# Splitting the upright product reductions between GpSimd and VectorE, with a new reduction schedule

A Trainium2 kernel in raw Bass, reviewed for correctness before it was run.

## The reference

~~~python
import numpy as np
import jax
import jax.numpy as jnp
def _softmax(x, axis=-1):
    return jax.nn.softmax(x, axis=axis)
def _gelu(x):
    return jax.nn.gelu(x, approximate=True)
def _silu(x):
    return jax.nn.silu(x)
def _sigmoid(x):
    return jax.nn.sigmoid(x)
def _layernorm(x, axis=-1, eps=1e-05):
    m = jnp.mean(x, axis=axis, keepdims=True)
    v = jnp.var(x, axis=axis, keepdims=True)
    return (x - m) / jnp.sqrt(v + eps)
def _scatter_add(tgt, idx, src, axis=0):
    return tgt.at[idx].add(src)
def _segment_sum(src, seg, n):
    return jax.ops.segment_sum(src, seg, n)
kernel_name = 'mk_dlrm_tower_d1_rec_r8_17b2c2'
def setup_inputs(seed: int=0):
    np.random.seed(seed)
    _w = jnp.asarray
    def _rec_inputs():
        import jax
        import jax.numpy as jnp
        _tk = jax.random.key(seed)
        dense_ctx = jax.random.normal(jax.random.fold_in(_tk, 190), (2048, 16), jnp.float32)
        ids = jnp.stack([jax.random.randint(jax.random.fold_in(_tk, 200 + f), (2048,), 0, v, jnp.int32) for f, v in enumerate([1000, 125000, 12500, 1250, 12500, 125000, 1000, 12500, 125000, 1000, 1000, 1250, 12500, 12500, 1250, 1000, 1250, 12500, 1250, 12500, 1000, 1000, 1000, 12500, 1250, 1250, 1250, 1000, 1250, 1000, 1000, 1000])], axis=1)
        tbl_0 = 0.05 * jax.random.normal(jax.random.fold_in(_tk, 500 + 0), (1000, 64), jnp.float32)
        tbl_1 = 0.05 * jax.random.normal(jax.random.fold_in(_tk, 500 + 1), (125000, 64), jnp.float32)
        tbl_2 = 0.05 * jax.random.normal(jax.random.fold_in(_tk, 500 + 2), (12500, 64), jnp.float32)
        tbl_3 = 0.05 * jax.random.normal(jax.random.fold_in(_tk, 500 + 3), (1250, 64), jnp.float32)
        tbl_4 = 0.05 * jax.random.normal(jax.random.fold_in(_tk, 500 + 4), (12500, 64), jnp.float32)
        tbl_5 = 0.05 * jax.random.normal(jax.random.fold_in(_tk, 500 + 5), (125000, 64), jnp.float32)
        tbl_6 = 0.05 * jax.random.normal(jax.random.fold_in(_tk, 500 + 6), (1000, 64), jnp.float32)
        tbl_7 = 0.05 * jax.random.normal(jax.random.fold_in(_tk, 500 + 7), (12500, 64), jnp.float32)
        tbl_8 = 0.05 * jax.random.normal(jax.random.fold_in(_tk, 500 + 8), (125000, 64), jnp.float32)
        tbl_9 = 0.05 * jax.random.normal(jax.random.fold_in(_tk, 500 + 9), (1000, 64), jnp.float32)
        tbl_10 = 0.05 * jax.random.normal(jax.random.fold_in(_tk, 500 + 10), (1000, 64), jnp.float32)
        tbl_11 = 0.05 * jax.random.normal(jax.random.fold_in(_tk, 500 + 11), (1250, 64), jnp.float32)
        tbl_12 = 0.05 * jax.random.normal(jax.random.fold_in(_tk, 500 + 12), (12500, 64), jnp.float32)
        tbl_13 = 0.05 * jax.random.normal(jax.random.fold_in(_tk, 500 + 13), (12500, 64), jnp.float32)
        tbl_14 = 0.05 * jax.random.normal(jax.random.fold_in(_tk, 500 + 14), (1250, 64), jnp.float32)
        tbl_15 = 0.05 * jax.random.normal(jax.random.fold_in(_tk, 500 + 15), (1000, 64), jnp.float32)
        tbl_16 = 0.05 * jax.random.normal(jax.random.fold_in(_tk, 500 + 16), (1250, 64), jnp.float32)
        tbl_17 = 0.05 * jax.random.normal(jax.random.fold_in(_tk, 500 + 17), (12500, 64), jnp.float32)
        tbl_18 = 0.05 * jax.random.normal(jax.random.fold_in(_tk, 500 + 18), (1250, 64), jnp.float32)
        tbl_19 = 0.05 * jax.random.normal(jax.random.fold_in(_tk, 500 + 19), (12500, 64), jnp.float32)
        tbl_20 = 0.05 * jax.random.normal(jax.random.fold_in(_tk, 500 + 20), (1000, 64), jnp.float32)
        tbl_21 = 0.05 * jax.random.normal(jax.random.fold_in(_tk, 500 + 21), (1000, 64), jnp.float32)
        tbl_22 = 0.05 * jax.random.normal(jax.random.fold_in(_tk, 500 + 22), (1000, 64), jnp.float32)
        tbl_23 = 0.05 * jax.random.normal(jax.random.fold_in(_tk, 500 + 23), (12500, 64), jnp.float32)
        tbl_24 = 0.05 * jax.random.normal(jax.random.fold_in(_tk, 500 + 24), (1250, 64), jnp.float32)
        tbl_25 = 0.05 * jax.random.normal(jax.random.fold_in(_tk, 500 + 25), (1250, 64), jnp.float32)
        tbl_26 = 0.05 * jax.random.normal(jax.random.fold_in(_tk, 500 + 26), (1250, 64), jnp.float32)
        tbl_27 = 0.05 * jax.random.normal(jax.random.fold_in(_tk, 500 + 27), (1000, 64), jnp.float32)
        tbl_28 = 0.05 * jax.random.normal(jax.random.fold_in(_tk, 500 + 28), (1250, 64), jnp.float32)
        tbl_29 = 0.05 * jax.random.normal(jax.random.fold_in(_tk, 500 + 29), (1000, 64), jnp.float32)
        tbl_30 = 0.05 * jax.random.normal(jax.random.fold_in(_tk, 500 + 30), (1000, 64), jnp.float32)
        tbl_31 = 0.05 * jax.random.normal(jax.random.fold_in(_tk, 500 + 31), (1000, 64), jnp.float32)
        _rk = jax.random.fold_in(_tk, 7)
        W_top1 = 0.0441942 * jax.random.normal(jax.random.fold_in(_tk, 801), (512, 512), jnp.float32)
        W_top2 = 0.0441942 * jax.random.normal(jax.random.fold_in(_tk, 802), (512, 256), jnp.float32)
        W_top3 = 0.0625 * jax.random.normal(jax.random.fold_in(_tk, 803), (256, 1), jnp.float32)
        b_top1 = jnp.zeros((512,), jnp.float32)
        b_top2 = jnp.zeros((256,), jnp.float32)
        return (dense_ctx, ids, tbl_0, tbl_1, tbl_2, tbl_3, tbl_4, tbl_5, tbl_6, tbl_7, tbl_8, tbl_9, tbl_10, tbl_11, tbl_12, tbl_13, tbl_14, tbl_15, tbl_16, tbl_17, tbl_18, tbl_19, tbl_20, tbl_21, tbl_22, tbl_23, tbl_24, tbl_25, tbl_26, tbl_27, tbl_28, tbl_29, tbl_30, tbl_31, W_top1, b_top1, W_top2, b_top2, W_top3)
    dense_ctx, ids, tbl_0, tbl_1, tbl_2, tbl_3, tbl_4, tbl_5, tbl_6, tbl_7, tbl_8, tbl_9, tbl_10, tbl_11, tbl_12, tbl_13, tbl_14, tbl_15, tbl_16, tbl_17, tbl_18, tbl_19, tbl_20, tbl_21, tbl_22, tbl_23, tbl_24, tbl_25, tbl_26, tbl_27, tbl_28, tbl_29, tbl_30, tbl_31, W_top1, b_top1, W_top2, b_top2, W_top3 = _rec_inputs()
    def _L0_rec_setup():
        import jax, jax.numpy as jnp
        import numpy as np
        B = 256
        NUM_FIELDS = 32
        EMBED = 64
        P = NUM_FIELDS * (NUM_FIELDS - 1) // 2
        _ROW, _COL = np.triu_indices(NUM_FIELDS, k=1)
        ROW_IDX = jnp.asarray(_ROW, dtype=jnp.int32)
        COL_IDX = jnp.asarray(_COL, dtype=jnp.int32)
        key = jax.random.key(seed)
        k1, k2 = jax.random.split(key)
        emb_inputs = jax.random.normal(k1, (B, NUM_FIELDS, EMBED), dtype=jnp.float32)
        fan_in = P * EMBED
        fan_out = EMBED
        std = float(np.sqrt(2.0 / (fan_in + fan_out)))
        kernel = jax.random.normal(k2, (EMBED, P, EMBED), dtype=jnp.float32) * std
        return {'emb_inputs': emb_inputs, 'kernel': kernel}
    _L0_rec_all = _L0_rec_setup()
    _L0_rec_in = {k: v for k, v in _L0_rec_all.items() if k in ('kernel',)}
    del _L0_rec_all
    return {'dense_ctx': dense_ctx, 'ids': ids, 'tbl_0': tbl_0, 'tbl_1': tbl_1, 'tbl_2': tbl_2, 'tbl_3': tbl_3, 'tbl_4': tbl_4, 'tbl_5': tbl_5, 'tbl_6': tbl_6, 'tbl_7': tbl_7, 'tbl_8': tbl_8, 'tbl_9': tbl_9, 'tbl_10': tbl_10, 'tbl_11': tbl_11, 'tbl_12': tbl_12, 'tbl_13': tbl_13, 'tbl_14': tbl_14, 'tbl_15': tbl_15, 'tbl_16': tbl_16, 'tbl_17': tbl_17, 'tbl_18': tbl_18, 'tbl_19': tbl_19, 'tbl_20': tbl_20, 'tbl_21': tbl_21, 'tbl_22': tbl_22, 'tbl_23': tbl_23, 'tbl_24': tbl_24, 'tbl_25': tbl_25, 'tbl_26': tbl_26, 'tbl_27': tbl_27, 'tbl_28': tbl_28, 'tbl_29': tbl_29, 'tbl_30': tbl_30, 'tbl_31': tbl_31, 'W_top1': W_top1, 'b_top1': b_top1, 'W_top2': W_top2, 'b_top2': b_top2, 'W_top3': W_top3, 'L0_rec_kernel': _L0_rec_in['kernel']}
def reference(dense_ctx, ids, tbl_0, tbl_1, tbl_2, tbl_3, tbl_4, tbl_5, tbl_6, tbl_7, tbl_8, tbl_9, tbl_10, tbl_11, tbl_12, tbl_13, tbl_14, tbl_15, tbl_16, tbl_17, tbl_18, tbl_19, tbl_20, tbl_21, tbl_22, tbl_23, tbl_24, tbl_25, tbl_26, tbl_27, tbl_28, tbl_29, tbl_30, tbl_31, W_top1, b_top1, W_top2, b_top2, W_top3, L0_rec_kernel):
    import jax
    import jax.numpy as jnp
    def _L0_rec_ref(emb_inputs, kernel):
        import jax, jax.numpy as jnp
        import numpy as np
        B = 256
        NUM_FIELDS = 32
        EMBED = 64
        P = NUM_FIELDS * (NUM_FIELDS - 1) // 2
        _ROW, _COL = np.triu_indices(NUM_FIELDS, k=1)
        ROW_IDX = jnp.asarray(_ROW, dtype=jnp.int32)
        COL_IDX = jnp.asarray(_COL, dtype=jnp.int32)
        p = emb_inputs[:, ROW_IDX]
        q = emb_inputs[:, COL_IDX]
        return jnp.einsum('bne,hne,bnh->bn', p, kernel, q)
    e = jnp.stack([tbl_0[ids[:, 0]], tbl_1[ids[:, 1]], tbl_2[ids[:, 2]], tbl_3[ids[:, 3]], tbl_4[ids[:, 4]], tbl_5[ids[:, 5]], tbl_6[ids[:, 6]], tbl_7[ids[:, 7]], tbl_8[ids[:, 8]], tbl_9[ids[:, 9]], tbl_10[ids[:, 10]], tbl_11[ids[:, 11]], tbl_12[ids[:, 12]], tbl_13[ids[:, 13]], tbl_14[ids[:, 14]], tbl_15[ids[:, 15]], tbl_16[ids[:, 16]], tbl_17[ids[:, 17]], tbl_18[ids[:, 18]], tbl_19[ids[:, 19]], tbl_20[ids[:, 20]], tbl_21[ids[:, 21]], tbl_22[ids[:, 22]], tbl_23[ids[:, 23]], tbl_24[ids[:, 24]], tbl_25[ids[:, 25]], tbl_26[ids[:, 26]], tbl_27[ids[:, 27]], tbl_28[ids[:, 28]], tbl_29[ids[:, 29]], tbl_30[ids[:, 30]], tbl_31[ids[:, 31]]], axis=1)
    z = _L0_rec_ref(e, L0_rec_kernel)
    z = z.reshape(z.shape[0], -1)
    h = jnp.concatenate([z, dense_ctx], axis=1)
    h = jnp.maximum(h @ W_top1 + b_top1, 0.0)
    h = jnp.maximum(h @ W_top2 + b_top2, 0.0)
    y = h @ W_top3
    return y
_drawn_inputs = setup_inputs
def setup_inputs(seed=0):
    import zlib
    import numpy as np
    out = dict(_drawn_inputs(seed))
    spreads = {'b_top1': (0.0, 0.1), 'b_top2': (0.0, 0.1)}
    factors = {'tbl_0': 8.0,
     'tbl_1': 8.0,
     'tbl_2': 8.0,
     'tbl_3': 8.0,
     'tbl_4': 8.0,
     'tbl_5': 8.0,
     'tbl_6': 8.0,
     'tbl_7': 8.0,
     'tbl_8': 8.0,
     'tbl_9': 8.0,
     'tbl_10': 8.0,
     'tbl_11': 8.0,
     'tbl_12': 8.0,
     'tbl_13': 8.0,
     'tbl_14': 8.0,
     'tbl_15': 8.0,
     'tbl_16': 8.0,
     'tbl_17': 8.0,
     'tbl_18': 8.0,
     'tbl_19': 8.0,
     'tbl_20': 8.0,
     'tbl_21': 8.0,
     'tbl_22': 8.0,
     'tbl_23': 8.0,
     'tbl_24': 8.0,
     'tbl_25': 8.0,
     'tbl_26': 8.0,
     'tbl_27': 8.0,
     'tbl_28': 8.0,
     'tbl_29': 8.0,
     'tbl_30': 8.0,
     'tbl_31': 8.0,
     'L0_rec_kernel': 8.0}
    for name, (base, spread) in spreads.items():
        noise = np.random.default_rng([zlib.crc32(name.encode()), seed]).standard_normal(out[name].shape)
        drawn = base * np.exp(spread * noise) if base else spread * noise
        out[name] = jnp.asarray(drawn.astype(out[name].dtype))
    for name, factor in factors.items():
        out[name] = (out[name] * factor).astype(out[name].dtype)
    return out
~~~

## The kernel before

This version passed the check below.

~~~python
from contextlib import ExitStack
import concourse.bass as bass
from concourse import mybir
ALU = mybir.AluOpType
ACT = mybir.ActivationFunctionType
AX_X = mybir.AxisListType.X
F32 = mybir.dt.float32
I32 = mybir.dt.int32
U32 = mybir.dt.uint32
P = 128
BANK = 512
GF = 8
GS = GF // 2
T_RING = 3
SHARED_RING = 6
TURNED_RING = 8
BURST = 4
SUM_LAG = 5
LAST_SUM_LAG = 3
QUAD = 32
ORDER = ("first second",
         "turned0 cross0 cross0 turned0 first second",
         "turned0 cross1 turned1 cross0 cross0 turned1 cross1 turned0 first second",
         "cross0 cross1 turned2 cross0 turned1 turned2 cross0 cross1 turned2 cross0 turned1 turned2 first second")
PAUSE_AFTER = 4
EVAC_LEAD_0 = 3
EVAC_LEAD = 1
DVE_SHARE = {"cross": 6, "first": 8, "second": 8}
LAST_SHARE = {30: 9, 31: 11}
K_LEAD = 3
MIXED_CROSS = (0, 1, 3)
TR_STEP = (-4, -1, 2, 15)
Z_STEP = 3
MLP_STEP = {("l1", 0): (1, 9), ("l1", 1): (1, 18), ("l1", 2): (1, 23), ("l1", 3): (2, 6),
            ("l2", 0): (2, 10), ("l2", 1): (2, 18), ("l3", 0): (2, 22)}
LAST_STEP = {("l1", 0): (1, 10), ("l1", 1): (1, 13), ("l1", 2): (1, 18), ("l1", 3): (1, 20),
             ("l2", 0): (1, 21), ("l2", 1): (1, 27), ("l3", 0): (1, 28)}
def plan(fields):
    slots = []
    for h in range(fields // GF):
        f = [GF * h + x for x in range(GF)]
        n = 0
        for word in ORDER[h].split():
            if word[:-1] in ("cross", "turned"):
                kind, g, a = word[:-1], int(word[-1]), n // h
                new, old = f[2 * a:2 * a + 2], [GF * g + x for x in range(GF)]
                n += 1
                if kind == "cross":
                    slots.append(((kind, g, h, a), [[(new[x], j) for j in old] for x in (0, 1)]))
                else:
                    slots.append(((kind, g, h, a), [[(i, j) for i in old[x::2] for j in new] for x in (0, 1)]))
            elif word == "first":
                slots.append(((word, h, h, GS - 1), [[(i, j) for i in (f[x], f[x + 2]) for j in f[4:8]] for x in (0, 1)]))
            else:
                slots.append(((word, h, h, GS - 1),
                              [[(f[i + 4 * k], f[j + 4 * k]) for k in (0, 1) for i, j in ((2, 1), (0, 2), (0, 3))],
                               [(f[i + 4 * k], f[j + 4 * k]) for k in (0, 1) for i, j in ((1, 0), (3, 1), (3, 2))]]))
    return slots
def bank_of(kind, x):
    return 1 - x if kind == "second" else x
def placed(kind, halves):
    return halves[1] + halves[0] if kind == "second" else halves[0] + halves[1]
def runs(pairs):
    out = []
    for m, (i, _) in enumerate(pairs):
        if out and out[-1][0] == i:
            out[-1][2] += 1
        else:
            out.append([i, m, 1])
    return out
def z_columns(slots, dense):
    turned = [s for s, ((kind, *_), _) in enumerate(slots) if kind == "turned"]
    rest = QUAD - 2 * len(turned)
    pieces = [2 * P + QUAD * q + 2 * len(turned) + x for q in range(2 * P // QUAD) for x in range(rest)]
    dense_at, pieces = pieces[:dense], pieces[dense:]
    cross = [s for s, ((kind, *_), _) in enumerate(slots) if kind == "cross"]
    mixed = [cross[n] for n in MIXED_CROSS]
    at, columns = 0, []
    for s, ((kind, *_), halves) in enumerate(slots):
        n = len(halves[0]) + len(halves[1])
        if kind == "turned":
            k = turned.index(s)
            columns.append([2 * P + q % 2 * P + q // 2 * QUAD + 2 * k + j for q in range(n // 2) for j in (0, 1)])
        elif s in mixed:
            columns.append(pieces[:n])
            pieces = pieces[n:]
        else:
            columns.append(list(range(at, at + n)))
            at += n
    assert at == 2 * P and not pieces
    return columns, dense_at
def dlrm_tower(nc, dense, ids, tables, W1, b1, W2, b2, W3, KT, out):
    B, DC = dense.shape
    NF = len(tables)
    D = tables[0].shape[1]
    H1, H2 = W2.shape
    TILES = B // P
    NP = NF * (NF - 1) // 2
    GROUPS = NF // GF
    KC = W1.shape[0] // P
    M1, M2 = H1 // P, H2 // P
    SLOTS = plan(NF)
    NS = len(SLOTS)
    SIZE = [len(halves[0]) + len(halves[1]) for _, halves in SLOTS]
    K_AT = [sum(SIZE[:s]) for s in range(NS)]
    UPRIGHT = [s for s in range(NS) if SLOTS[s][0][0] != "turned"]
    TURNED = [s for s in range(NS) if SLOTS[s][0][0] == "turned"]
    Z_COLUMNS, DENSE_AT = z_columns(SLOTS, DC)
    ZB = KC - 2
    assert sum(SIZE) == NP and NP + DC == KC * P and KC == 4 and 2 * D == P and TILES % 2 == 0
    assert sorted(sum(Z_COLUMNS, DENSE_AT)) == list(range(KC * P))
    REST = QUAD - 2 * len(TURNED)
    assert len(TURNED) % BURST == 0 and DC % REST == 0 and len(UPRIGHT) % 2 == 0 and SHARED_RING % 2 == 0
    MIXED = [n for n, s in enumerate(UPRIGHT) if Z_COLUMNS[s][0] >= ZB * P]
    LAST_MIXED = max(MIXED, default=-1)
    FIRST_BLOCK = 1 + max(n for n, s in enumerate(UPRIGHT) if Z_COLUMNS[s][0] < P)
    STEPS = TILES * NS
    first_right = [min(s for s, (k, _) in enumerate(SLOTS) if k[2] == g) for g in range(GROUPS)]
    first_own = [min(s for s, (k, _) in enumerate(SLOTS) if k[1] == k[2] == g) for g in range(GROUPS)]
    pairs = [{(min(x), max(x)) for half in halves for x in half} for _, halves in SLOTS]
    assert len(set().union(*pairs)) == NP
    last_right = [max(s for s, (k, _) in enumerate(SLOTS) if k[2] == g) for g in range(GROUPS)]
    MLPS = [(0,)] + [(2 * x - 1, 2 * x) for x in range(1, TILES // 2)] + [(TILES - 1,)]
    MLP_OF = {t: x for x, tiles in enumerate(MLPS) for t in tiles}
    REDUCES = [[tuple(UPRIGHT[n:n + 2]) for n in range(0, len(UPRIGHT), 2)] for t in range(TILES)]
    REDUCES[-1][-1:] = [(s,) for s in UPRIGHT[-2:]]
    def reduces_of(n):
        t, n = divmod(n, len(UPRIGHT))
        return sum(map(len, REDUCES[:t])) + sum(UPRIGHT.index(some[0]) < n for some in (REDUCES[t] if t < TILES else []))
    upright_at = {(t, s): len(UPRIGHT) * t + n for t in range(TILES) for n, s in enumerate(UPRIGHT)}
    turned_at = {(t, s): len(TURNED) * t + n for t in range(TILES) for n, s in enumerate(TURNED)}
    bursts = len(TURNED) // BURST
    burst_at = {NS * t + TURNED[BURST * n + BURST - 1] + (LAST_SUM_LAG if t == TILES - 1 else SUM_LAG): (t, n)
                for t in range(TILES) for n in range(bursts)}
    assert len(burst_at) == TILES * bursts
    evac_at = {NS * t + TURNED[-1] + SUM_LAG: t for t in range(TILES - 1)}
    STACKS = GROUPS * GS
    UNITS = [[range(0, GS), *(range(x, x + 1) for x in range(GS, STACKS))]]
    UNITS += [[range(GS * g, GS * g + GS) for g in range(GROUPS)]] * (TILES - 1)
    def unit_of(t, stack):
        return next(n for n, unit in enumerate(UNITS[t]) if stack in unit)
    uses = []
    for n, unit in enumerate(UNITS[0]):
        g, a = unit[0] // GS, unit[0] % GS
        uses.append((first_right[g] + g * a - 1, "tr", 0, n))
    for t in range(1, TILES):
        for g in range(GROUPS):
            uses.append((NS * t + TR_STEP[g], "tr", t, g))
    for t in range(TILES - 1):
        uses.append((NS * (t + 1) + Z_STEP, "z", t, 0))
    for x, tiles in enumerate(MLPS[:-1]):
        for (what, m), at in (LAST_STEP if tiles[-1] == TILES - 2 else MLP_STEP).items():
            uses.append((NS * (tiles[-1] + at[0]) + at[1], what, x, m))
    uses.sort(key=lambda x: x[0])
    ordinal = {use[1:]: n for n, use in enumerate(uses)}
    for x, tiles in enumerate(MLPS[:-1]):
        order = [ordinal["z", t, 0] for t in tiles] + [ordinal["l1", x, m] for m in range(M1)]
        order += [ordinal["l2", x, m] for m in range(M2)] + [ordinal["l3", x, 0]]
        assert order == sorted(order) and (x == 0 or ordinal["l2", x - 1, M2 - 1] < ordinal["l1", x, 0])
    uses_at = {}
    for n, (at, *use) in enumerate(uses):
        uses_at.setdefault(at, []).append((n, *use))
    ctx = ExitStack()
    with ctx:
        def sb(name, shape, dt):
            return ctx.enter_context(nc.sbuf_tensor(name, shape, dt))
        def sem(name):
            return ctx.enter_context(nc.semaphore(name))
        kst = sb("kst", [P, NP * D // 2], F32)
        E = sb("E", [P, 2, NF, D], F32)
        eT = sb("eT", [P, 2, NF // 2, P], F32)
        prod = sb("prod", [P, SHARED_RING, 2 * BANK], F32)
        prod_t = sb("prod_t", [P, TURNED_RING, 2 * BANK], F32)
        z = sb("z", [P, 2, KC * P], F32)
        zT = sb("zT", [P, 2, KC, 2 * P], F32)
        h1T = sb("h1T", [P, M1, 2 * P], F32)
        h2T = sb("h2T", [P, M2, 2 * P], F32)
        w1 = sb("w1", [P, KC, H1], F32)
        w2 = sb("w2", [P, M1, H2], F32)
        w3 = sb("w3", [P, M2], F32)
        b1c = sb("b1c", [P, M1], F32)
        b2c = sb("b2c", [P, M2], F32)
        ident = sb("ident", [P, P], F32)
        ones = sb("ones", [P, 2 * QUAD - 2], F32)
        idx = sb("idx", [P, TILES, NF], I32)
        y = sb("y", [1, 2, 2 * P], F32)
        pause = sb("pause", [P, BANK], F32)
        T = ctx.enter_context(nc.psum_tensor("T", [P, T_RING, 2 * BANK], F32))
        psE = ctx.enter_context(nc.psum_tensor("psE", [P, BANK], F32))
        psZ = ctx.enter_context(nc.psum_tensor("psZ", [P, BANK], F32))
        idx_first = sem("idx_first")
        idx_rest = sem("idx_rest")
        gathered_0 = [sem(f"gathered_0_{x}") for x in range(STACKS)]
        gathered = [[sem(f"gathered{u}_{g}") for g in range(GROUPS)] for u in range(2)]
        dense_in = [sem(f"dense_in{u}") for u in range(2)]
        weights_in = sem("weights_in")
        k_in = [sem(f"k_in{s}") for s in range(NS)]
        ident_0 = sem("ident_0")
        ident_1 = sem("ident_1")
        z_zero = sem("z_zero")
        ones_0 = sem("ones_0")
        ones_1 = sem("ones_1")
        paused = sem("paused")
        bank_full = sem("bank_full")
        bank_free = sem("bank_free")
        t_ready = sem("t_ready")
        mult_done = sem("mult_done")
        dve_reduced = sem("dve_reduced")
        act_reduced = sem("act_reduced")
        summed = sem("summed")
        z_block_out = sem("z_block_out")
        tail_pe = sem("tail_pe")
        tail_act = sem("tail_act")
        tail_dve = sem("tail_dve")
        y_out = [sem(f"y_out{u}") for u in range(2)]
        def share(t, s):
            return LAST_SHARE.get(s, DVE_SHARE[SLOTS[s][0][0]]) if t == TILES - 1 else DVE_SHARE[SLOTS[s][0][0]]
        ends = [T[:, (STEPS - 3 + x) % T_RING, BANK * y:BANK * y + P] for x in range(3) for y in (0, 1)]
        Z_OUT, L1_OUT = (ends[0], ends[4]), (psE[:, 0:P], ends[1], ends[2], ends[3])
        L2_OUT, L3_OUT = (ends[5], psZ[:, 0:P]), ends[0]
        LAST_ZT = (len(MLPS) - 1) % 2
        def k_cols(s):
            return slice(K_AT[s] * D // 2, (K_AT[s] + SIZE[s]) * D // 2)
        def place(t, s):
            return prod[:, upright_at[t, s] % SHARED_RING, :]
        def place_turned(t, s):
            return prod_t[:, turned_at[t, s] % TURNED_RING, :]
        def s_ring(t, s):
            return (NS * t + s) % T_RING
        block = ctx.enter_context(nc.Block())
        @block.sync
        def _(sp):
            def load_k(s):
                sp.dma_start(kst[:, k_cols(s)], KT[:, k_cols(s)]).then_inc(k_in[s], 16)
            def load_dense(t):
                to = z[:, t % 2, ZB * P:ZB * P + DC // REST * QUAD].rearrange("p (q c) -> p q c", c=QUAD)[:, :, QUAD - REST:QUAD]
                sp.dma_start(to, dense[bass.ts(t, P), :].rearrange("p (q c) -> p q c", c=REST)).then_inc(dense_in[t % 2], 16)
            def store_y(x):
                start, size = MLPS[x][0] * P, len(MLPS[x]) * P
                sp.dma_start(out[:, start:start + size], y[:, x % 2, 0:size]).then_inc(y_out[x % 2], 16)
            sp.dma_start(idx[:, 0, :], ids[0:P, :]).then_inc(idx_first, 16)
            for s in range(NS):
                stack = GS * SLOTS[s][0][2] + SLOTS[s][0][3] - K_LEAD
                if SLOTS[s][0][2] > 0 and (stack < 0 or SLOTS[s][0][2:] != SLOTS[s - 1][0][2:]):
                    sp.wait_ge(gathered_0[max(0, stack)], 16 * 2)
                load_k(s)
                if s == first_own[1]:
                    sp.dma_start(idx[:, 1:TILES, :], ids[P:B, :].rearrange("(t p) f -> p t f", p=P)).then_inc(idx_rest, 16)
            sp.wait_ge(z_zero, 1)
            load_dense(0)
            load_dense(1)
            sp.wait_ge(gathered_0[STACKS - 1], 16 * 2)
            sp.dma_start(w1[:, :, :], W1.rearrange("(k p) m -> p k m", p=P)).then_inc(weights_in, 16)
            sp.dma_start(w2[:, :, :], W2.rearrange("(k p) m -> p k m", p=P)).then_inc(weights_in, 16)
            sp.dma_start(w3[:, :], W3).then_inc(weights_in, 16)
            sp.dma_start(b1c[:, :], b1).then_inc(weights_in, 16)
            sp.dma_start(b2c[:, :], b2).then_inc(weights_in, 16)
            for t in range(TILES):
                if t >= 1 and t + 1 < TILES:
                    sp.wait_ge(summed, bursts * t)
                    load_dense(t + 1)
                for x, tiles in enumerate(MLPS[:-1]):
                    if ordinal["l3", x, 0] < ordinal.get(("z", t, 0), len(uses)) and (
                            t == 0 or ordinal["l3", x, 0] >= ordinal["z", t - 1, 0]):
                        sp.wait_ge(bank_free, ordinal["l3", x, 0] + 1)
                        store_y(x)
            sp.wait_ge(tail_act, 6)
            store_y(len(MLPS) - 1)
            for u in range(2):
                sp.wait_ge(y_out[u], 16 * len(MLPS[u::2]))
        @block.gpsimd
        def _(pool):
            def gather(t, f):
                u, g = t % 2, f // GF
                if t == 0 and f == 0:
                    pool.wait_ge(idx_first, 16)
                if t == 1 and f == 0:
                    pool.wait_ge(idx_rest, 16)
                if t >= 1 and NS * (t - 1) + f > 0:
                    pool.wait_ge(mult_done, NS * (t - 1) + f)
                nc.gpsimd.indirect_dma_start(
                    out=E[:, u, f, :], out_offset=None, in_=tables[f],
                    in_offset=bass.IndirectOffsetOnAxis(ap=idx[:, t, f:f + 1].bitcast(U32), axis=0),
                ).then_inc(gathered[u][g] if t else gathered_0[f // 2], 16)
            def keep_apart(n):
                if n > 0:
                    pool.wait_ge(paused, n)
                nc.gpsimd.memset(pause[:, :], 0.0).then_inc(paused, 1)
            nc.gpsimd.memset(ident[:, :], 0.0).then_inc(ident_0, 1)
            nc.gpsimd.memset(z[:, :, ZB * P:KC * P], 0.0).then_inc(z_zero, 1)
            for f in range(GF):
                gather(0, f)
                if f % PAUSE_AFTER == PAUSE_AFTER - 1:
                    keep_apart(f // PAUSE_AFTER)
            pool.wait_ge(ident_0, 1)
            nc.gpsimd.affine_select(out=ident[:, :], in_=ident[:, :], compare_op=ALU.not_equal, fill=1.0,
                                    base=0, pattern=[[-1, P]], channel_multiplier=1).then_inc(ident_1, 1)
            for f in range(GF, NF):
                gather(0, f)
                if f % PAUSE_AFTER == PAUSE_AFTER - 1:
                    keep_apart(f // PAUSE_AFTER)
            for t in range(1, TILES):
                for f in range(NF):
                    gather(t, f)
        @block.scalar
        def _(act):
            def evacuate(n, what, x, m):
                act.wait_ge(bank_full, n + 1)
                if what == "tr":
                    unit = UNITS[x][m]
                    last = nc.scalar.activation(eT[:, x % 2, unit[0]:unit[-1] + 1, :],
                                                psE[:, 0:len(unit) * P].rearrange("p (a b) -> p a b", b=P), ACT.Copy)
                elif what == "z":
                    at = MLPS[MLP_OF[x]].index(x) * P
                    last = nc.scalar.activation(zT[:, MLP_OF[x] % 2, 0:ZB, at:at + P], psE[:, 0:ZB * P].rearrange("p (k b) -> p k b", b=P), ACT.Copy)
                else:
                    size = len(MLPS[x]) * P
                    if what == "l1":
                        last = nc.scalar.activation(h1T[:, m, 0:size], psE[:, 0:size], ACT.Relu, bias=b1c[:, m:m + 1])
                    elif what == "l2":
                        last = nc.scalar.activation(h2T[:, m, 0:size], psE[:, 0:size], ACT.Relu, bias=b2c[:, m:m + 1])
                    else:
                        if x >= 2:
                            act.wait_ge(y_out[x % 2], 16 * (x // 2))
                        last = nc.scalar.activation(y[:, x % 2, 0:size], psE[0:1, 0:size], ACT.Copy)
                last.then_inc(bank_free, 1)
            def evacuate_block(t):
                at = MLPS[MLP_OF[t]].index(t) * P
                act.wait_ge(summed, bursts * (t + 1))
                nc.scalar.activation(zT[:, MLP_OF[t] % 2, ZB:KC, at:at + P], psZ[:, 0:2 * P].rearrange("p (k b) -> p k b", b=P), ACT.Copy).then_inc(z_block_out, 1)
            def reduce(t, s):
                act.wait_ge(mult_done, NS * t + s + 1)
                if t == 0 and s == UPRIGHT[0]:
                    act.wait_ge(z_zero, 1)
                if s == UPRIGHT[0] and t >= 2:
                    act.wait_ge(bank_full, ordinal["z", t - 2, 0] + 1)
                    act.wait_ge(summed, bursts * (t - 1))
                for m in range(share(t, s), SIZE[s]):
                    x = place(t, s)[:, m * D:(m + 1) * D]
                    last = nc.scalar.activation(x, x, ACT.Copy, accum_out=z[:, t % 2, Z_COLUMNS[s][m]:Z_COLUMNS[s][m] + 1])
                last.then_inc(act_reduced, 1)
            evacs_at = {}
            for at, some in uses_at.items():
                lead = EVAC_LEAD_0 if at < NS else EVAC_LEAD
                evacs_at.setdefault(max(-1, at - lead), []).extend(some)
            first_layer = True
            for n, *use in evacs_at.get(-1, []):
                evacuate(n, *use)
            for t in range(TILES):
                for s in range(NS):
                    if NS * t + s in evac_at:
                        evacuate_block(evac_at[NS * t + s])
                    for n, what, x, m in evacs_at.get(NS * t + s, []):
                        if what == "l1" and first_layer:
                            act.wait_ge(weights_in, 5 * 16)
                            first_layer = False
                        evacuate(n, what, x, m)
                    if (t, s) in upright_at:
                        reduce(t, s)
                    if (t, s) == (TILES - 1, NS - 3):
                        act.wait_ge(tail_pe, 1)
                        nc.scalar.activation(zT[:, LAST_ZT, 0, 0:P], Z_OUT[0], ACT.Copy).then_inc(tail_act, 1)
                        evacuate_block(TILES - 1)
            act.wait_ge(tail_pe, 2)
            nc.scalar.activation(zT[:, LAST_ZT, 1, 0:P], Z_OUT[1], ACT.Copy).then_inc(tail_act, 1)
            for m in (0, 2):
                act.wait_ge(tail_pe, 3 + m)
                nc.scalar.activation(h1T[:, m, 0:P], L1_OUT[m], ACT.Relu, bias=b1c[:, m:m + 1]).then_inc(tail_act, 1)
            act.wait_ge(tail_pe, 3 + M1)
            nc.scalar.activation(h2T[:, 0, 0:P], L2_OUT[0], ACT.Relu, bias=b2c[:, 0:1]).then_inc(tail_act, 1)
            act.wait_ge(tail_pe, 3 + M1 + M2)
            act.wait_ge(y_out[LAST_ZT], 16 * ((len(MLPS) - 1) // 2))
            nc.scalar.activation(y[:, LAST_ZT, 0:P], L3_OUT[0:1], ACT.Copy).then_inc(tail_act, 1)
        @block.vector
        def _(dve):
            def multiply(t, s):
                (kind, g, h, a), _ = SLOTS[s]
                u = t % 2
                dve.wait_ge(t_ready, NS * t + s + 1)
                if kind == "turned":
                    if t == 0 or s == first_right[h] or SLOTS[s - 1][0][0] != "turned":
                        dve.wait_ge(bank_free, ordinal["tr", t, unit_of(t, GS * h + a)] + 1)
                    n = turned_at[t, s] - TURNED_RING
                    if n >= 0:
                        dve.wait_ge(summed, n // BURST + 1)
                    j = (GF * h) // 2 + a
                    nc.vector.tensor_tensor(place_turned(t, s).rearrange("p (q b) -> p q b", b=P),
                                            T[:, s_ring(t, s), :].rearrange("p (q b) -> p q b", b=P),
                                            eT[:, u, j:j + 1, :].broadcast_to([P, 2 * GS, P]), ALU.mult).then_inc(mult_done, 1)
                    return
                if s == first_own[h]:
                    if t == 0:
                        for x in range(GS * h, GS * h + GS):
                            dve.wait_ge(gathered_0[x], 16 * 2)
                    else:
                        dve.wait_ge(gathered[u][h], 16 * GF * ((t + 1) // 2))
                before = upright_at[t, s] - SHARED_RING + 1
                if before > 0:
                    dve.wait_ge(act_reduced, before)
                    dve.wait_ge(dve_reduced, reduces_of(before))
                p = place(t, s)[:, 0:SIZE[s] * D].rearrange("p (x m h) -> p x m h", x=2, h=D)
                ts = T[:, s_ring(t, s), :].rearrange("p (x m h) -> p x m h", x=2, h=D)
                right = E[:, u, GF * g:GF * g + GF, :]
                if kind == "cross":
                    last = nc.vector.tensor_tensor(p, ts, right.unsqueeze(1).broadcast_to([P, 2, GF, D]), ALU.mult)
                elif kind == "first":
                    rights = right[:, 4:8, :].rearrange("p f h -> p (f h)").unsqueeze(1).broadcast_to([P, 4, 4 * D])
                    last = nc.vector.tensor_tensor(place(t, s).rearrange("p (k m) -> p k m", k=4),
                                                   T[:, s_ring(t, s), :].rearrange("p (k m) -> p k m", k=4), rights, ALU.mult)
                else:
                    rights = bass.AP(right.tensor, right.offset, [list(right.ap[0]), [D, 2], [4 * D, 2], [1, 3 * D]])
                    last = nc.vector.tensor_tensor(p.rearrange("p x (k m) h -> p x k (m h)", k=2),
                                                   ts[:, :, 0:6, :].rearrange("p x (k m) h -> p x k (m h)", k=2), rights, ALU.mult)
                last.then_inc(mult_done, 1)
            def reduce(t, some):
                k, at = share(t, some[0]), Z_COLUMNS[some[0]][0]
                by = Z_COLUMNS[some[-1]][0] - at if len(some) > 1 else P
                for n, s in enumerate(some):
                    assert share(t, s) == k and Z_COLUMNS[s][:k] == list(range(at + n * by, at + n * by + k))
                dve.wait_ge(mult_done, NS * t + some[-1] + 1)
                ring = upright_at[t, some[0]] % SHARED_RING
                p = prod[:, ring:ring + len(some), 0:k * D].rearrange("p x (n h) -> p x n h", h=D)
                to = z[:, t % 2, at:at + k]
                nc.vector.tensor_reduce(bass.AP(to.tensor, to.offset, [list(to.ap[0]), [by, len(some)], [1, k]]), p, AX_X, ALU.add).then_inc(dve_reduced, 1)
            nc.vector.memset(ones[:, :], 0.0).then_inc(ones_0, 1)
            dve.wait_ge(ones_0, 1)
            for x in (0, 1):
                nc.vector.memset(ones[x * D:x * D + D, QUAD - 2 + x:QUAD - 1 + x], 1.0).then_inc(ones_1, 1)
            for at in range(STEPS + 1):
                t, s = at // NS, at % NS
                if at < STEPS:
                    multiply(t, s)
                    if t == 0 and s == UPRIGHT[0]:
                        dve.wait_ge(z_zero, 1)
                    if s == UPRIGHT[0] and t >= 2:
                        dve.wait_ge(bank_full, ordinal["z", t - 2, 0] + 1)
                        dve.wait_ge(summed, bursts * (t - 1))
                t, s = (at - 1) // NS, (at - 1) % NS
                for some in REDUCES[t] if at >= 1 else []:
                    if some[-1] == s:
                        reduce(t, some)
            def relu(o, x, bias):
                nc.vector.tensor_scalar(o, x, bias, 0.0, ALU.add, ALU.max).then_inc(tail_dve, 1)
            for m in (1, 3):
                dve.wait_ge(tail_pe, 3 + m)
                relu(h1T[:, m, 0:P], L1_OUT[m], b1c[:, m:m + 1])
            dve.wait_ge(tail_pe, 4 + M1)
            relu(h2T[:, 1, 0:P], L2_OUT[1], b2c[:, 1:2])
        @block.tensor
        def _(pe):
            def transpose_unit(t, n):
                unit = UNITS[t][n]
                if t > 0:
                    pe.wait_ge(gathered[t % 2][n], 16 * GF * ((t + 1) // 2))
                for at, x in enumerate(unit):
                    f = 2 * x
                    if t == 0:
                        pe.wait_ge(gathered_0[x], 16 * 2)
                    last = nc.tensor.transpose(psE[:, at * P:(at + 1) * P], E[:, t % 2, f:f + 2, :].rearrange("p f h -> p (f h)"), ident[:, :])
                last.then_inc(bank_full, 1)
            def transpose_z(t):
                pe.wait_ge(dve_reduced, reduces_of(len(UPRIGHT) * (t + 1)))
                pe.wait_ge(act_reduced, len(UPRIGHT) * (t + 1))
                for k in range(ZB):
                    last = nc.tensor.transpose(psE[:, k * P:(k + 1) * P], z[:, t % 2, k * P:(k + 1) * P], ident[:, :])
                return last
            def layer(o, w, src, blocks, part):
                for k in range(blocks)[part]:
                    last = nc.tensor.matmul(o, w(k), src[:, k, :], start=(k == 0), stop=(k == blocks - 1))
                return last
            def dense_layer(what, x, m, size, o, part=slice(None)):
                if what == "l1":
                    return layer(o, lambda k: w1[:, k, m * P:(m + 1) * P], zT[:, x % 2, :, 0:size], KC, part)
                if what == "l2":
                    return layer(o, lambda k: w2[:, k, m * P:(m + 1) * P], h1T[:, :, 0:size], M1, part)
                return layer(o[0:1], lambda k: w3[:, k:k + 1], h2T[:, :, 0:size], M2, part)
            def wait_inputs(what, x, m):
                if what == "l1" and m == 0:
                    if x == 0:
                        pe.wait_ge(weights_in, 5 * 16)
                    pe.wait_ge(z_block_out, MLPS[x][-1] + 1)
            def use_bank(n, what, x, m):
                if n > 0:
                    pe.wait_ge(bank_free, n)
                if what == "tr":
                    transpose_unit(x, m)
                elif what == "z":
                    transpose_z(x).then_inc(bank_full, 1)
                else:
                    wait_inputs(what, x, m)
                    size = len(MLPS[x]) * P
                    dense_layer(what, x, m, size, psE[:, 0:size]).then_inc(bank_full, 1)
            def products(t, s):
                (kind, g, h, a), halves = SLOTS[s]
                if t == 0:
                    pe.wait_ge(k_in[s], 16)
                if t == 0 or s == first_right[h]:
                    pe.wait_ge(bank_free, ordinal["tr", t, unit_of(t, GS * h + a)] + 1)
                if NS * t + s >= T_RING:
                    pe.wait_ge(mult_done, NS * t + s - T_RING + 1)
                at = K_AT[s] * D // 2
                if kind == "turned":
                    for m in range(GS):
                        for x in (0, 1):
                            rows = slice(x * D, x * D + D)
                            last = nc.tensor.matmul(T[:, s_ring(t, s), x * BANK + m * P:x * BANK + (m + 1) * P],
                                                    kst[rows, at + m * P:at + (m + 1) * P], eT[rows, t % 2, GS * g + m, :],
                                                    start=True, stop=True)
                    last.then_inc(t_ready, 1)
                    return
                parts = [runs(half) for half in halves]
                order = [(x, *part) for both in zip(*parts) for x, part in enumerate(both)]
                order += [(x, *part) for x in (0, 1) for part in parts[x][min(map(len, parts)):]]
                for x, i, m, w in order:
                    rows = slice(x * D, x * D + D)
                    assert i % 2 == x
                    bank = bank_of(kind, x) * BANK
                    last = nc.tensor.matmul(T[:, s_ring(t, s), bank + m * D:bank + (m + w) * D],
                                            eT[rows, t % 2, i // 2, :], kst[rows, at + m * D:at + (m + w) * D], start=True, stop=True)
                last.then_inc(t_ready, 1)
            def sum_burst(t, n):
                pe.wait_ge(mult_done, NS * t + TURNED[BURST * n + BURST - 1] + 1)
                if n == 0 and t == 0:
                    pe.wait_ge(ones_1, 2)
                if n == 0 and t > 0:
                    pe.wait_ge(z_block_out, t)
                if n == 0:
                    pe.wait_ge(dve_reduced, reduces_of(len(UPRIGHT) * t + LAST_MIXED + 1))
                    pe.wait_ge(act_reduced, len(UPRIGHT) * t + LAST_MIXED + 1)
                    pe.wait_ge(dense_in[t % 2], 16 * (t // 2 + 1))
                    for k in (0, 1):
                        nc.tensor.matmul(psZ[:, k * P:(k + 1) * P], z[:, t % 2, (ZB + k) * P:(ZB + k + 1) * P], ident[:, :],
                                         is_transpose=True, start=(k == 0), stop=False)
                for k in range(BURST * n, BURST * n + BURST):
                    p = place_turned(t, TURNED[k])
                    for c in range(P // QUAD):
                        last = nc.tensor.matmul(psZ[c * QUAD:(c + 1) * QUAD, 0:2 * P], ones[:, QUAD - 2 - 2 * k:2 * QUAD - 2 - 2 * k],
                                                p[:, 2 * c * P:(2 * c + 2) * P], start=False, stop=(k == len(TURNED) - 1))
                last.then_inc(summed, 1)
            pe.wait_ge(ident_1, 1)
            for n, *use in uses_at.get(-1, []):
                use_bank(n, *use)
            for at in range(STEPS):
                products(at // NS, at % NS)
                for n, *use in uses_at.get(at, []):
                    use_bank(n, *use)
                if at in burst_at and at < STEPS - 1:
                    sum_burst(*burst_at[at])
            def transpose_last(k, slots):
                pe.wait_ge(dve_reduced, reduces_of(len(UPRIGHT) * (TILES - 1) + slots))
                pe.wait_ge(act_reduced, len(UPRIGHT) * (TILES - 1) + slots)
                nc.tensor.transpose(Z_OUT[k], z[:, (TILES - 1) % 2, k * P:(k + 1) * P], ident[:, :]).then_inc(tail_pe, 1)
            def last_l1(m, k):
                return nc.tensor.matmul(L1_OUT[m], w1[:, k, m * P:(m + 1) * P], zT[:, LAST_ZT, k, 0:P], start=(k == 2), stop=(k == 1))
            pe.wait_ge(mult_done, STEPS - 2)
            transpose_last(0, FIRST_BLOCK)
            for at in range(STEPS - 1, STEPS + LAST_SUM_LAG):
                if at in burst_at:
                    sum_burst(*burst_at[at])
            pe.wait_ge(bank_free, len(uses))
            pe.wait_ge(z_block_out, TILES)
            for m in range(M1):
                if m == 2:
                    pe.wait_ge(mult_done, STEPS - 1)
                for k in (2, 3):
                    last_l1(m, k)
            pe.wait_ge(tail_act, 1)
            for m in range(M1):
                last_l1(m, 0)
            pe.wait_ge(mult_done, STEPS)
            transpose_last(1, len(UPRIGHT))
            pe.wait_ge(tail_act, 2)
            for m in range(M1):
                last_l1(m, 1).then_inc(tail_pe, 1)
            for k in range(M1):
                if k % 2:
                    pe.wait_ge(tail_dve, k // 2 + 1)
                else:
                    pe.wait_ge(tail_act, 3 + k // 2)
                for m in range(M2):
                    last = nc.tensor.matmul(L2_OUT[m], w2[:, k, m * P:(m + 1) * P], h1T[:, k, 0:P], start=(k == 0), stop=(k == M1 - 1))
                    if k == M1 - 1:
                        last.then_inc(tail_pe, 1)
            for k in range(M2):
                if k:
                    pe.wait_ge(tail_dve, 3)
                else:
                    pe.wait_ge(tail_act, 5)
                last = nc.tensor.matmul(L3_OUT[0:1], w3[:, k:k + 1], h2T[:, k, 0:P], start=(k == 0), stop=(k == M2 - 1))
            last.then_inc(tail_pe, 1)
def kernel(**inputs):
    import numpy as np
    import concourse.bacc as bacc
    from concourse.bass_utils import run_bass_kernel_spmd
    nc = bacc.Bacc("TRN2", target_bir_lowering=False, num_devices=1)
    arrays = {}
    def given(name, a):
        a = np.ascontiguousarray(a)
        arrays[name] = a
        return nc.dram_tensor(name, a.shape, mybir.dt.from_np(a.dtype), kind="ExternalInput").ap()
    fields = inputs["ids"].shape[1]
    args = [given(n, inputs[n]) for n in ("dense_ctx", "ids")]
    args.append([given(f"tbl_{f}", inputs[f"tbl_{f}"]) for f in range(fields)])
    def number(i, j):
        i, j = min(i, j), max(i, j)
        return i * (fields - 1) - i * (i - 1) // 2 + j - i - 1
    slots = plan(fields)
    W1 = np.asarray(inputs["W_top1"])
    pairs = W1.shape[0] - inputs["dense_ctx"].shape[1]
    columns, dense_at = z_columns(slots, W1.shape[0] - pairs)
    W1z = np.empty_like(W1)
    for s, ((kind, *_), halves) in enumerate(slots):
        W1z[columns[s]] = W1[[number(i, j) for i, j in placed(kind, halves)]]
    W1z[dense_at] = W1[pairs:]
    args += [given("W_top1", W1z), given("b_top1", np.asarray(inputs["b_top1"]).reshape(-1, P).T),
             given("W_top2", inputs["W_top2"]), given("b_top2", np.asarray(inputs["b_top2"]).reshape(-1, P).T),
             given("W_top3", np.asarray(inputs["W_top3"]).reshape(-1, P).T)]
    k = np.asarray(inputs["L0_rec_kernel"])
    rows = [np.concatenate([k[:, number(i, j), :].T if i < j else k[:, number(i, j), :]
                            for _, halves in slots for i, j in halves[x]], axis=1) for x in (0, 1)]
    args.append(given("K_T", np.concatenate(rows, axis=0)))
    batch = inputs["ids"].shape[0]
    out = nc.dram_tensor("y_out_dram", (1, batch), F32, kind="ExternalOutput").ap()
    dlrm_tower(nc, *args, out)
    r = run_bass_kernel_spmd(nc, [arrays], core_ids=[0])
    return r.results[0]["y_out_dram"].reshape(batch, 1)
~~~

## The change

VectorE's `tensor_reduce` over 64-wide products runs at one element per cycle, so for selected slot pairs GpSimd first adds the upper 32 columns of each product onto the lower 32, in place. VectorE then reduces only 32 columns. To give GpSimd time, the reduce of a halved pair is issued `HALF_LAG` steps after the pair's last multiply instead of one. The set of halved pairs differs for the first, middle and last batch tiles, and VectorE takes a slightly larger share of some cross slots.

~~~diff
--- before.py
+++ after.py
@@ -25,8 +25,13 @@
 PAUSE_AFTER = 4
 EVAC_LEAD_0 = 3
 EVAC_LEAD = 1
 DVE_SHARE = {"cross": 6, "first": 8, "second": 8}
+HALVED_SHARE = {9: 7, 11: 7, 21: 7, 24: 7}
+HALVED = (11, 14, 19, 24, 27)
+HALVED_0 = (19, 24, 27)
+HALVED_LAST = (4, 7, 11, 14, 17, 19, 24, 27)
+HALF_LAG = 3
 LAST_SHARE = {30: 9, 31: 11}
 K_LEAD = 3
 MIXED_CROSS = (0, 1, 3)
 TR_STEP = (-4, -1, 2, 15)
@@ -123,8 +128,17 @@
     MLPS = [(0,)] + [(2 * x - 1, 2 * x) for x in range(1, TILES // 2)] + [(TILES - 1,)]
     MLP_OF = {t: x for x, tiles in enumerate(MLPS) for t in tiles}
     REDUCES = [[tuple(UPRIGHT[n:n + 2]) for n in range(0, len(UPRIGHT), 2)] for t in range(TILES)]
     REDUCES[-1][-1:] = [(s,) for s in UPRIGHT[-2:]]
+    def halved(t):
+        return HALVED_0 if t == 0 else HALVED_LAST if t == TILES - 1 else HALVED
+    def halves_of(t, s):
+        return sum(len(halved(x)) for x in range(t)) + halved(t).index(s) + 1
+    reduce_at, steps = {}, 0
+    for t in range(TILES):
+        for some in REDUCES[t]:
+            steps = max(steps, NS * t + some[-1] + (HALF_LAG if some[-1] in halved(t) else 1))
+            reduce_at.setdefault(steps, []).append((t, some))
     def reduces_of(n):
         t, n = divmod(n, len(UPRIGHT))
         return sum(map(len, REDUCES[:t])) + sum(UPRIGHT.index(some[0]) < n for some in (REDUCES[t] if t < TILES else []))
     upright_at = {(t, s): len(UPRIGHT) * t + n for t in range(TILES) for n, s in enumerate(UPRIGHT)}
@@ -204,8 +218,9 @@
         bank_full = sem("bank_full")
         bank_free = sem("bank_free")
         t_ready = sem("t_ready")
         mult_done = sem("mult_done")
+        half_done = sem("half_done")
         dve_reduced = sem("dve_reduced")
         act_reduced = sem("act_reduced")
         summed = sem("summed")
         z_block_out = sem("z_block_out")
@@ -213,9 +228,11 @@
         tail_act = sem("tail_act")
         tail_dve = sem("tail_dve")
         y_out = [sem(f"y_out{u}") for u in range(2)]
         def share(t, s):
-            return LAST_SHARE.get(s, DVE_SHARE[SLOTS[s][0][0]]) if t == TILES - 1 else DVE_SHARE[SLOTS[s][0][0]]
+            if t == TILES - 1 and s in LAST_SHARE:
+                return LAST_SHARE[s]
+            return HALVED_SHARE.get(s, DVE_SHARE[SLOTS[s][0][0]])
         ends = [T[:, (STEPS - 3 + x) % T_RING, BANK * y:BANK * y + P] for x in range(3) for y in (0, 1)]
         Z_OUT, L1_OUT = (ends[0], ends[4]), (psE[:, 0:P], ends[1], ends[2], ends[3])
         L2_OUT, L3_OUT = (ends[5], psZ[:, 0:P]), ends[0]
         LAST_ZT = (len(MLPS) - 1) % 2
@@ -281,8 +298,13 @@
                 nc.gpsimd.indirect_dma_start(
                     out=E[:, u, f, :], out_offset=None, in_=tables[f],
                     in_offset=bass.IndirectOffsetOnAxis(ap=idx[:, t, f:f + 1].bitcast(U32), axis=0),
                 ).then_inc(gathered[u][g] if t else gathered_0[f // 2], 16)
+            def halve(t, some):
+                k, ring = share(t, some[0]), upright_at[t, some[0]] % SHARED_RING
+                pool.wait_ge(mult_done, NS * t + some[-1] + 1)
+                p = prod[:, ring:ring + len(some), 0:k * D].rearrange("p x (n h) -> p x n h", h=D)
+                nc.gpsimd.tensor_tensor(p[:, :, :, 0:D // 2], p[:, :, :, 0:D // 2], p[:, :, :, D // 2:D], ALU.add).then_inc(half_done, 1)
             def keep_apart(n):
                 if n > 0:
                     pool.wait_ge(paused, n)
                 nc.gpsimd.memset(pause[:, :], 0.0).then_inc(paused, 1)
@@ -298,11 +320,15 @@
             for f in range(GF, NF):
                 gather(0, f)
                 if f % PAUSE_AFTER == PAUSE_AFTER - 1:
                     keep_apart(f // PAUSE_AFTER)
-            for t in range(1, TILES):
+            for t in range(1, TILES + 1):
                 for f in range(NF):
-                    gather(t, f)
+                    if t < TILES:
+                        gather(t, f)
+                    for some in REDUCES[t - 1]:
+                        if some[-1] == f - 1 and some[-1] in halved(t - 1):
+                            halve(t - 1, some)
         @block.scalar
         def _(act):
             def evacuate(n, what, x, m):
                 act.wait_ge(bank_full, n + 1)
@@ -416,11 +442,15 @@
                 k, at = share(t, some[0]), Z_COLUMNS[some[0]][0]
                 by = Z_COLUMNS[some[-1]][0] - at if len(some) > 1 else P
                 for n, s in enumerate(some):
                     assert share(t, s) == k and Z_COLUMNS[s][:k] == list(range(at + n * by, at + n * by + k))
-                dve.wait_ge(mult_done, NS * t + some[-1] + 1)
                 ring = upright_at[t, some[0]] % SHARED_RING
                 p = prod[:, ring:ring + len(some), 0:k * D].rearrange("p x (n h) -> p x n h", h=D)
+                if some[-1] in halved(t):
+                    dve.wait_ge(half_done, halves_of(t, some[-1]))
+                    p = p[:, :, :, 0:D // 2]
+                else:
+                    dve.wait_ge(mult_done, NS * t + some[-1] + 1)
                 to = z[:, t % 2, at:at + k]
                 nc.vector.tensor_reduce(bass.AP(to.tensor, to.offset, [list(to.ap[0]), [by, len(some)], [1, k]]), p, AX_X, ALU.add).then_inc(dve_reduced, 1)
             nc.vector.memset(ones[:, :], 0.0).then_inc(ones_0, 1)
             dve.wait_ge(ones_0, 1)
@@ -434,12 +464,10 @@
                         dve.wait_ge(z_zero, 1)
                     if s == UPRIGHT[0] and t >= 2:
                         dve.wait_ge(bank_full, ordinal["z", t - 2, 0] + 1)
                         dve.wait_ge(summed, bursts * (t - 1))
-                t, s = (at - 1) // NS, (at - 1) % NS
-                for some in REDUCES[t] if at >= 1 else []:
-                    if some[-1] == s:
-                        reduce(t, some)
+                for t, some in reduce_at.get(at, []):
+                    reduce(t, some)
             def relu(o, x, bias):
                 nc.vector.tensor_scalar(o, x, bias, 0.0, ALU.add, ALU.max).then_inc(tail_dve, 1)
             for m in (1, 3):
                 dve.wait_ge(tail_pe, 3 + m)
~~~

## The check

The check is the build for the chip, then a run in the instruction-level simulator with its race detector on. The run must end, and the outputs must be finite and agree with the reference within bounds. The ways it can end:

A. it passes
B. a data race: two accesses to the same memory (SBUF, PSUM or DRAM) that nothing orders, a PSUM bank conflict among them
C. a semaphore race: a wait that different increments can meet, or an increment or clear that is not ordered with a wait and can change what the wait sees
D. deadlock or hang: instructions wait on each other for ever, whether the build finds the cycle, the simulator stops, or the run times out
E. NaN or inf turns up in an output or on the way
F. wrong values: finite, but they differ from the reference by more than the check allows
G. a read of memory that was never written or still holds another tile's data, or an access out of bounds
H. the build refuses the kernel: no space, an operand or instruction that the hardware rules do not allow, or a check of the builder such as low-precision accumulation
I. the chip stops the program with an error

## The review, before the run

The plan gives NS = 32 and TILES = 16. `TURNED` is 2, 5, 8, 10, 13, 15, 20, 22, 23, 26, 28, 29. The upright pairs are (0,1), (3,4), (6,7), (9,11), (12,14), (16,17), (18,19), (21,24), (25,27), (30,31).

**Halving in `prod`.**
- GpSimd waits `mult_done` for the pair's last slot before it reads and writes columns 0 to k*D.
- ACT works in place only on columns from `share` upward, so the two are disjoint.
- VectorE waits `half_done` before reducing. A later multiply into that slot follows this wait on the same queue and also waits `dve_reduced`. No race found.
- The add reads and writes only each partition's own data, in fp32. The operand has three free dims, as the existing multiplies do.

**`half_done` counts.** GpSimd is the only incrementer and works in `REDUCES` order. `halves_of` counts in the same order. Every halved slot is at most 27, so `some[-1] == f - 1` is met for some f up to 31. The extra trip t = 16 covers the last tile.

**Shares and columns.** Slots 9 and 11, and 21 and 24, are each raised to 7 together. The pieces of mixed slot 11 come in runs of 8, so the contiguity assert holds. ACT uses the same `share`.

**Product ring against delayed reduces.** Middle-tile reduces fall at steps 2, 5, 8, 14, 17, 18, 22, 27, 30, 32. The multiplies that need them come later: slot 18 needs the step-14 reduce, slot 21 the step-17 one, slot 30 the step-22 one. The next tile's slots 0 and 3 need steps 27 and 30. The last tile moves pairs (3,4), (6,7) and (16,17) to 7, 10 and 20, before slots 12, 16 and 25. VectorE never waits on its own future reduce.

**PE waits on `dve_reduced`.** `transpose_z` runs after products of step 3 of the next tile, and the last reduce is at step 0 there, so it is safe.

`sum_burst(t, 0)` waits for `reduces_of(len(UPRIGHT) * t + LAST_MIXED + 1)`. The mixed cross slots are 3, 4 and 11, and slot 11 has upright index 7, so `LAST_MIXED` is 7. The wait therefore covers pair (9,11).
- Middle tiles: the burst is at 10 + `SUM_LAG` = step 15. The reduce is at 11 + 3 = 14, behind multiply 14, whose products PE has already issued. This works.
- Tile 0: `HALVED_0` lacks 11, so that reduce stays at step 12.
- Last tile: the burst uses `LAST_SUM_LAG` = 3, so it is at 10 + 3 = step 13, global 480 + 13 = 493. `HALVED_LAST` contains 11, so the reduce moves from step 12 to step 14, global 494.

Tracing the last tile: PE issues products 493, so `t_ready` is 494. It then enters `sum_burst(15, 0)` and waits for `dve_reduced` >= 150 + 4 = 154. VectorE has done 153 reduces: 150 from earlier tiles, then those at 482, 487 and 490. The 154th is in `reduce_at[494]`.

The VectorE loop calls `multiply(t, s)` before the reduces of the same step. That multiply first does `dve.wait_ge(t_ready, NS * t + s + 1)`, which is 495. Only products 494 can supply it, and PE issues those after the burst. PE waits for VectorE and VectorE waits for PE, with no other incrementer of either semaphore.

GpSimd speed does not matter here, since `half_done` may already be high enough. In the old schedule the reduce sat at step 12, behind multiply 12, so PE could pass.

The place that deserves the least trust is `HALF_LAG` on pair (9,11) of the last tile against the shorter `LAST_SUM_LAG`. Nothing earlier in the run looks wrong, so the stall should be the first failure.

A 3%, B 2%, C 1%, D 91%, E 0.5%, F 1%, G 0.5%, H 1%, I 0%.

Forecast: D.

## The result

The version deadlocked.

~~~text
DeadlockException: Deadlock detected!
simulate(): machine quiescent with 22 timeline(s) still parked — deadlock:
  core 0 I-12898: parked on SemWait { wait: SyncWait { sync_type: semaphore, id: 172, ant_name: Some("dve_reduced"), wait_mode: sem_ge_imm, wait_value: Some(154), wait_reg: None }, receive_overhead_ns: 12 }
  core 0 I-13139: parked on DeviceAcquire { device: Engine { engine: Pool, component: WAIT_STAGE }, role: OTHER, parts: DeviceParts { mask: 65535, mode: 0 } }
  core 0 I-150: parked on SemWait { wait: SyncWait { sync_type: semaphore, id: 168, ant_name: Some("bank_free"), wait_mode: sem_ge_imm, wait_value: Some(144), wait_reg: None }, receive_overhead_ns: 0 }
  core 0 I-2348: parked on SemWait { wait: SyncWait { sync_type: semaphore, id: 170, ant_name: Some("mult_done"), wait_mode: sem_ge_imm, wait_value: Some(495), wait_reg: None }, receive_overhead_ns: 35 }
  core 0 I-2350: parked on DeviceAcquire { device: Engine { engine: Pool, component: WAIT_STAGE }, role: OTHER, parts: DeviceParts { mask: 65535, mode: 0 } }
  core 0 I-2352: parked on DeviceAcquire { device: Engine { engine: Pool, component: WAIT_STAGE }, role: OTHER, parts: DeviceParts { mask: 65535, mode: 0 } }
  core 0 I-2354: parked on DeviceAcquire { device: Engine { engine: Pool, component: WAIT_STAGE }, role: OTHER, parts: DeviceParts { mask: 65535, mode: 0 } }
  core 0 I-2356: parked on DeviceAcquire { device: Engine { engine: Pool, component: WAIT_STAGE }, role: OTHER, parts: DeviceParts { mask: 65535, mode: 0 } }
  core 0 I-5542: parked on SemWait { wait: SyncWait { sync_type: semaphore, id: 167, ant_name: Some("bank_full"), wait_mode: sem_ge_imm, wait_value: Some(139), wait_reg: None }, receive_overhead_ns: 8 }
  core 0 I-5544: parked on DeviceAcquire { device: Engine { engine: Activation, component: WAIT_STAGE }, role: OTHER, parts: DeviceParts { mask: 65535, mode: 0 } }
  core 0 I-5545: parked on DeviceAcquire { device: Engine { engine: Activation, component: WAIT_STAGE }, role: OTHER, parts: DeviceParts { mask: 65535, mode: 0 } }
  core 0 I-5546: parked on DeviceAcquire { device: Engine { engine: Activation, component: WAIT_STAGE }, role: OTHER, parts: DeviceParts { mask: 65535, mode: 0 } }
  core 0 I-5547: parked on DeviceAcquire { device: Engine { engine: Activation, component: WAIT_STAGE }, role: OTHER, parts: DeviceParts { mask: 65535, mode: 0 } }
  core 0 I-5548: parked on DeviceAcquire { device: Engine { engine: Activation, component: WAIT_STAGE }, role: OTHER, parts: DeviceParts { mask: 65535, mode: 0 } }
[cut]
~~~

## The repair

A later version passed the same check. Against the failing version:

~~~diff
--- before.py
+++ after.py
@@ -26,10 +26,10 @@
 EVAC_LEAD_0 = 3
 EVAC_LEAD = 1
 DVE_SHARE = {"cross": 6, "first": 8, "second": 8}
-HALVED_SHARE = {9: 7, 11: 7, 21: 7, 24: 7}
-HALVED = (11, 14, 19, 24, 27)
+HALVED_SHARE = {12: 7, 14: 7, 21: 7, 24: 7}
+HALVED = (7, 14, 19, 24, 27)
 HALVED_0 = (19, 24, 27)
-HALVED_LAST = (4, 7, 11, 14, 17, 19, 24, 27)
+HALVED_LAST = (7, 14, 17, 19, 24, 27)
 HALF_LAG = 3
 LAST_SHARE = {30: 9, 31: 11}
 K_LEAD = 3
~~~

## Why

**The cause.** Two new entries act together on slot 11 of the last batch tile: `HALVED_LAST = (4, 7, 11, 14, 17, 19, 24, 27)` and `HALF_LAG = 3`. They schedule its reduce later than the TensorE wait placed by `LAST_SUM_LAG` allows.

The first sum burst of the last tile is placed by `LAST_SUM_LAG = 3`. There are 32 slots per tile and 16 tiles, so the last tile starts at step 480. `TURNED[3]` is 10, which puts the burst at step 480 + 10 + 3 = 493.

The burst executes `pe.wait_ge(dve_reduced, reduces_of(len(UPRIGHT) * t + LAST_MIXED + 1))`. Slot 11 is a mixed cross slot with upright index 7, so `LAST_MIXED` is 7. The wait value is 150 reduces from earlier tiles plus four of this tile, 154. The fourth is pair (9,11).

The new schedule puts that reduce at 480 + 11 + 3 = 494. Before the change it ran at 480 + 11 + 1 = 492.

**Order on each queue.**
- TensorE runs `products` for step 493, then that step's bank uses, then the burst's wait for 154. `products` for step 494, which raises `t_ready` to 495, comes after that wait.
- VectorE at step 494 calls `multiply(t, s)` first, and that begins with `dve.wait_ge(t_ready, NS * t + s + 1)`, here 495. The 154th reduce follows in the same step.

TensorE therefore waits for a reduce that lies behind VectorE's wait, and VectorE waits for products that lie behind TensorE's wait. In the code only VectorE's reduces increment `dve_reduced`, and only TensorE's `products` increments `t_ready`.

**The printed entries.** The `SemWait` lines do not name their engine; the values, together with where each wait stands in the code, identify them.
- `dve_reduced` 154 is the burst's wait.
- `mult_done` 495 is `halve` for pair (12,14): 480 + 14 + 1. Its neighbours are parked in the Pool wait stage. In code order GpSimd has already passed the (9,11) halving, so GpSimd is not what holds the reduce back.
- `bank_full` 139 is ScalarE waiting for use 138. Of 144 bank uses, the last six fall at steps 495, 498, 500, 501, 507 and 508, so use 138 is the transpose at step 495, behind the burst.
- `bank_free` 144 is the sync engine waiting to store the result of tiles 13 and 14.

**The repair.** The line that cures it is `HALVED_LAST = (7, 14, 17, 19, 24, 27)`, because it drops 11. The (9,11) reduce returns to step 492, after a multiply whose products TensorE issues before the burst. This removes the cycle itself; it does not merely quiet the check.

The rest is not needed for this deadlock:
- Dropping 4 moves the (3,4) reduce from 487 to 485. Both are before 493.
- `HALVED` exchanging 11 for 7 concerns the middle tiles. There the burst uses `SUM_LAG = 5` and sits at step 15, while the reduce was at step 14. The failing run got through those tiles.
- `HALVED_SHARE` moves the larger VectorE share from pair (9,11) to (12,14). It changes how many columns are reduced, not when.

Dropping only 11 from `HALVED_LAST` should suffice, since `halves_of` counts from the same tuple (not run).

**Not settled.** The tool output is cut, and VectorE's own parked entry is not in the part shown. Its wait on `t_ready` 495 follows from the code, and fits `mult_done` not having reached 495.

## On a chip

A chip would hang as well, most likely ending in an execution timeout: the cycle is in the program order of two engine queues and does not depend on timing. This rests on the code and on the Trainium skill's "Debugging Trainium Hangs", which lists an unsatisfiable set of semaphore waits as a cause of kernel hangs; no chip run is shown.

## The review in hindsight

The review was right, and named the exact wait value, 154, that the tool printed. The deciding step was to place the burst and the reduce by number for the last tile separately. It computed "step 13, global 480 + 13 = 493" from `LAST_SUM_LAG`, then found that "the reduce moves from step 12 to step 14, global 494".

It then looked at the order inside VectorE's step: "The VectorE loop calls `multiply(t, s)` before the reduces of the same step." That turned a one-step difference into a cycle through `t_ready`. It had found tile 0 and the middle tiles safe, and still counted the last tile separately instead of treating the lag as harmless everywhere.

It also ruled out the new GpSimd work as the cause, which the printed `mult_done` 495 entry bears out. No real flaw was found in the steps that led to the forecast.

## What to carry to other kernels

When a change delays work on one engine's in-order queue, list every wait on that work's semaphore and check which instructions now stand in front of it on its own queue. If one of those waits for something the waiter issues only later, the two engines lock. Redo the count for each special case of the schedule, such as a first or last tile with its own lag or set: here the middle tiles had one step to spare and the last tile fell one step short.
